# A change to a kernel

A Trainium2 kernel in raw Bass. Each change is traced through the code before it is run; then its result is given, and at the end why.

## The inputs

From the reference program:

~~~python
kernel_name = 'mk_early_fusion_d1_tok_img1024_r4_8daf4b'
~~~

The reference program's inputs, by name, type and shape:

~~~text
x: float32 [32, 3, 96, 96]
txt: float32 [32, 32, 256]
L0_tok_ln1_g: float32 [768]
L0_tok_ln1_b: float32 [768]
L0_tok_W_proj: float32 [768, 256]
L0_tok_b_proj: float32 [256]
L0_tok_ln2_g: float32 [256]
L0_tok_ln2_b: float32 [256]
L0_tok_cls_token: float32 [1, 1, 256]
L0_tok_pos_emb: float32 [1, 37, 256]
L0_attn_q_w: float32 [16, 64, 256]
L0_attn_q_b: float32 [16, 1, 64]
L0_attn_k_w: float32 [16, 64, 256]
L0_attn_k_b: float32 [16, 1, 64]
L0_attn_v_w: float32 [16, 64, 256]
L0_attn_v_b: float32 [16, 1, 64]
L0_attn_l_w: float32 [256, 1024]
L0_attn_l_b: float32 [1, 256]
L0_ffn_w_g: float32 [256, 8]
L0_ffn_c_fc: float32 [8, 256, 1024]
L0_ffn_c_proj: float32 [8, 1024, 256]
~~~

## The kernel

This version passes the check below. Parts that the changes do not touch are left out, as marked.

~~~python
from contextlib import ExitStack
import concourse.bass as bass
from concourse import mybir
F32 = mybir.dt.float32
F32R = mybir.dt.float32r
BF16 = mybir.dt.bfloat16
I32 = mybir.dt.int32
U32 = mybir.dt.uint32
ALU = mybir.AluOpType
ACT = mybir.ActivationFunctionType
AX = mybir.AxisListType.X
BATCH, SEQ, D = 32, 69, 256
NPATCH, NTXT, PD = 36, 32, 768
HEADS, HD = 16, 64
NEXP, FF, TOPK = 8, 1024, 2
# ... lines 16 to 20 left out
KD = D // 128
KP = PD // 128
KF = FF // 128
PAIRS = HEADS // 2
PT = BATCH * NPATCH // 128
PIECE = 3 * HEADS * HD // 6
VALUE_PIECES = (0, 4)
PAIR_PIECES = (1, 2, 3, 5)
A_LN = 3
PBUF = 5
WARM = 4
NOW = 3
BPG = 4
GROUPS = BATCH // BPG
GT = BPG * SEQ
TPG = 3
TR = GT // TPG
TILES = GROUPS * TPG
NQKV = 3 * PAIRS
VCOLS = PIECE
VTILES = 2 * TPG
UNITS = 2 * BPG
BANKS = 5
EARLY = 4
LEAD = 2
RING = 4
EACH = 2 * BPG
ALL = UNITS * GROUPS
ROW = D + 1 + NEXP
# ... lines 50 to 56 left out
PICKS = 11
# ... lines 58 to 86 left out
VALUE_RUNS = [[run for run in runs(0, SEQ) if run[3] == t] for t in range(TPG)]
def pair_columns(u, j):
    at = PAIR_PIECES[u // 2] * PIECE + (2 * (u % 2) + j) * 128
    return slice(at, at + 128)
# ... lines 91 to 97 stand in the diff
    def of(self, f):
        if self.k is None:
            return f(self.i)
        return self.k * (f(self.i + self.span) - f(self.i)) + f(self.i)
# ... lines 102 to 110 left out
def wait(eng, sem, step, f):
    assert step.k is None or f(step.i) >= 0
    if step.k is not None or f(step.i) > 0:
        eng.wait_ge(sem, step.of(f))
def wait_apart(eng, sem, step, f):
    wait(eng, sem, step, f)
    if step.k is not None:
        eng.nop(nofuse=True)
# ... lines 119 to 126 stand in the diff
              ("table", last, 0)]
    return {use: (n % BANKS, n // BANKS + 1) for n, use in enumerate(order)}
# ... lines 129 to 137 stand in the diff
    blocks = [("qkv", m + LEAD, j) for j in range(2)] if m + LEAD < ALL else []
# ... lines 139 to 144 stand in the diff
    if g >= 1 and u == 2:
        uses += [("ytr", g - 1, n) for n in range(2)]
    uses += [("value", n, 0) for n in value_tiles(m)]
    if g >= 1 and u == (7 if g + 1 < GROUPS else 6):
        uses += [("rank", g - 1, 0)]
    if g >= 1 and u in (0, 1):
        uses += [("proj", g - 1, u)]
    if g >= 2 and u == 3:
# ... lines 153 to 160 stand in the diff
    USE = bank_uses()
    x2_dram = nc.dram_tensor("token_rows", (TOKENS, ROW), F32, kind="Internal").ap()
    ctx = ExitStack()
    with ctx:
        def sb(name, shape, dt=F32, stack=ctx):
            return stack.enter_context(nc.sbuf_tensor(name, shape, dt))
        def sem(name):
            return ctx.enter_context(nc.semaphore(name))
# ... lines 169 to 175 stand in the diff
        rows = held[0:TR, :].rearrange("p (t d) -> p t d", d=D)
        xg = [held[0:XR, i * XT * ROW:(i + 1) * XT * ROW].rearrange("p (t n) -> p t n", n=ROW) for i in range(2)]
        ids = sb("ids", [TR, TILES, 1], I32)
        parts_of = sb("parts_of", [TR, TILES, PARTS])
# ... lines 180 to 184 left out
        minus1 = sb("minus1", [128, TPG])
# ... lines 186 to 190 left out
        sent = sb("sent", [TR, TPG, ROW])
# ... lines 192 to 198 left out
        e_gap = sb("e_gap", [TR, TPG])
        denom = sb("denom", [TR, TPG])
        prob = sb("prob", [TR, TOPK, TPG])
        part = sb("part", [TR, TOPK, TPG, NEXP])
        chosen = sb("chosen", [TR, TPG, TOPK, NEXP])
# ... lines 204 to 219 left out
        bmem = ctx.enter_context(ExitStack())
# ... lines 221 to 223 left out
        wl_lo = sb("wl_lo", [128, PAIRS, D], F32R, bmem)
        qk_all = sb("qk_all", [128, RING, 2, GT], F32, bmem)
        qkv = [qk_all[:, i, :, :] for i in range(RING)]
        with ExitStack() as rmem:
            raw0 = sb("raw0", [128, PAIRS * D + KP * D + 3 * PD], F32, rmem)
# ... lines 229 to 235 stand in the diff
        bq_sb = sb("bq_sb", [128, 2 * PAIRS], F32, bmem)
        bv_sb = sb("bv_sb", [TR, HEADS * HD], F32, bmem)
        bl_sb = sb("bl_sb", [128, KD], F32, bmem)
        wg_sb = sb("wg_sb", [128, KD, NEXP], F32, bmem)
        wg_mid = sb("wg_mid", [128, KD, NEXP], F32, bmem)
        part_of = sb("part_of", [128, 128], F32, bmem)
        z_stat = sb("z_stat", [128, 6], F32, bmem)
# ... lines 243 to 250 stand in the diff
            pT_lo0 = sb("pT_lo0", [128, KP, 128], F32R, amem)
            a_stat = sb("a_stat", [128, 2, 6], F32, amem)
# ... lines 253 to 261 left out
            spin = sb("spin", [128, D], BF16, amem)
        flat0 = raw0[:, :]
# ... lines 264 to 270 stand in the diff
        wp_raw = flat0[:, at:at + KP * D].rearrange("p (k n) -> p k n", k=KP)
        at += KP * D
# ... lines 273 to 276 left out
        with ExitStack() as smem:
# ... lines 278 to 283 left out
            m_mv = sb("m_mv", [TR, TPG, 2], F32, smem)
            m_rs = sb("m_rs", [TR, TPG], F32, smem)
# ... lines 286 to 305 left out
        s_const, s_wp, s_gain, s_bp, s_small, s_wll, s_pos, s_ident, s_class, s_text = (
            sem(n) for n in ("s_const", "s_wp", "s_gain", "s_bp", "s_small", "s_wll", "s_pos", "s_ident", "s_class", "s_text"))
        s_texts = sem("s_texts")
        s_wql = [sem(f"s_wql{i}") for i in range(6)]
        s_patch = [sem(f"s_patch{i}") for i in range(PBUF)]
        s_rows = [sem(f"s_rows{i}") for i in range(4)]
        s_spin, s_zeros, s_half, s_masks, s_n_rs, s_m_rs = (
            sem(n) for n in ("s_spin", "s_zeros", "s_half", "s_masks", "s_n_rs", "s_m_rs"))
        s_a_ln, s_a_std, s_z_rs, s_turned, s_stat, s_pT, s_pT_hi, s_pT_lo, s_z, s_z1, s_z_ln, s_zmul, s_zrow = (
            sem(n) for n in ("s_a_ln", "s_a_std", "s_z_rs", "s_turned", "s_stat", "s_pT", "s_pT_hi", "s_pT_lo", "s_z", "s_z1", "s_z_ln",
                             "s_zmul", "s_zrow"))
        s_wp_hi, s_wp_lo, s_wq_hi, s_wq_lo, s_wq_lo2, s_wl_hi, s_wl_lo, s_gb, s_cs, s_sums = (
            sem(n) for n in ("s_wp_hi", "s_wp_lo", "s_wq_hi", "s_wq_lo", "s_wq_lo2", "s_wl_hi", "s_wl_lo", "s_gb", "s_cs", "s_sums"))
        s_full = [sem(f"s_full{i}") for i in range(BANKS)]
        s_free = [sem(f"s_free{i}") for i in range(BANKS)]
        s_h, s_n_ln, s_xn, s_xT_hi, s_xT_lo = (sem(n) for n in ("s_h", "s_n_ln", "s_xn", "s_xT_hi", "s_xT_lo"))
# ... lines 322 to 328 stand in the diff
                             "s_prob", "s_ids", "s_sent"))
# ... lines 330 to 336 stand in the diff
        s_xe, s_xe_hi, s_xe_lo, s_mid, s_gelu, s_act_hi, s_act_lo, s_y, s_yrow, s_added = (
            sem(n) for n in ("s_xe", "s_xe_hi", "s_xe_lo", "s_mid", "s_gelu", "s_act_hi", "s_act_lo", "s_y", "s_yrow", "s_added"))
        y_banks = [lone[0], lone[1], pair[0][:, 0, :], pair[0][:, 1, :], lone[0], lone[1]]
        def use(kind, step, shift, c):
            bank = USE[(kind, step.i + shift, c)][0]
# ... lines 342 to 347 left out
        def _(sp):
            def load_patch(i):
                sp.dma_start(patch[i], patches[i]).then_inc(s_patch[i], 16)
            def load_wq(n):
                w = slice(n * PIECE, (n + 1) * PIECE)
                sp.dma_start(wq_raw[:, :, w], w_qkv.rearrange("(k p) n -> p k n", p=128)[:, :, w]).then_inc(s_wql[n], 16)
            def move_rows(i):
                sp.wait_ge(s_zrow, i + 1)
                for n, m, t, r in PATCH_RUNS[i]:
                    sp.dma_start(rows[r:r + m, t, :], z_row[i % 4][n:n + m, :]).then_inc(s_rows[i % 4], 16)
            sp.dma_start(ident[:, :], ident_in).then_inc(s_ident, 16)
            load_patch(0)
            sp.dma_start(wp_raw, w_proj.rearrange("(k p) n -> p k n", p=128)).then_inc(s_wp, 16)
# ... lines 361 to 396 left out
            sp.dma_start(parts_of[:, :, :], id_parts).then_inc(s_parts, 16)
            move_rows(PT - 1)
            out_tile = out.rearrange("(t p) d -> p t d", p=TR)
            def store_h(g):
                sp.wait_ge(s_h2, g + 1)
                sp.dma_start(out_tile[:, g * TPG:(g + 1) * TPG, :], h2[:, :, :]).then_inc(s_h2_out, 16)
            def move_values(n):
                g, k = divmod(n, VTILES)
                h, t = divmod(k, TPG)
                if g >= 1 and t == 0:
                    sp.wait_ge(s_val, UNITS * (g - 1) + (h + 1) * UNITS // 2)
                if n == TPG:
                    sp.wait_ge(s_wq_lo, 6)
                    sp.wait_ge(s_wq_lo2, 6)
# ... lines 411 to 425 stand in the diff
                sp.dma_start(raw_pj[:, :, :], c_proj[e].rearrange("o (k p) n -> p (o k) n", p=128)).then_inc(s_pjl, 16)
            bank, n = USE[("qkv", ALL - 1, 1)]
            sp.wait_ge(s_full[bank], n)
# ... lines 429 to 432 left out
            sp.wait_ge(s_ids, GROUPS)
            sp.wait_ge(s_x2, GROUPS)
            sp.dma_start(x2_tile[:, t, 0:D + 1], sent[:, :, 0:D + 1]).then_inc(s_last, 16)
            sp.wait_ge(s_prob, 6 * (GROUPS - 1) + 3)
            sp.dma_start(x2_tile[:, t, D + 1:], sent[:, :, D + 1:]).then_inc(s_last, 16)
            store_h(GROUPS - 1)
            def stage_d(st):
                if st.i + 1 < NEXP:
                    nxt = st.of(lambda i: i + 1)
                    if st.i == 0 and st.k is None:
                        sp.wait_ge(s_xg[0][1], 16 * XT // 2)
                    wait_apart(sp, s_fc_lo, st, lambda i: 4 * (i + 1))
                    load_fc(bass.ds(nxt, 1))
                    wait_apart(sp, s_pj_lo, st, lambda i: 4 * (i + 1))
                    load_pj(bass.ds(nxt, 1))
            sweep(sp, stage_d, NEXP, 1, 1, 2)
            sp.wait_ge(s_h2_out, 16 * GROUPS)
            sp.wait_ge(s_added, 16 * XT * NEXP)
        @block.gpsimd
        def _(pool):
# ... lines 453 to 480 left out
            def root(rs, st, ready, f, done):
                wait(pool, ready, st, f)
                pool.tensor_tensor(rs, rs, half[0:rs.shape[0], 0:rs.shape[1]], ALU.pow).then_inc(done, 1)
# ... lines 484 to 498 left out
            def low_wq(n):
                w = slice(n * PIECE, (n + 1) * PIECE)
                pool.wait_ge(s_wq_hi, n + 1)
                pool.tensor_tensor(wq_lo[:, 0, w], wq_raw[:, 0, w], f32(wq_hi[:, 0, w]), ALU.subtract).then_inc(s_wq_lo, 1)
# ... lines 503 to 505 left out
            def root_in(st, shift):
                root(n_rs[:, :], st, s_n_ln, lambda i: 3 * (i + shift + 1), s_n_rs)
# ... lines 508 to 537 left out
            def root_mid(st, shift):
                if st.i + shift >= 1:
                    wait_apart(pool, s_sent, st, lambda i: 16 * (i + shift))
                root(m_rs[:, :], st, s_m_ln, lambda i: 3 * (i + shift + 1), s_m_rs)
                g = st.of(lambda i: i + shift)
                t = slice(g * TPG, (g + 1) * TPG) if st.k is None else bass.ds(g * TPG, TPG)
                pool.tensor_copy(sent[:, :, D:D + 1].bitcast(I32), ids[:, t, :]).then_inc(s_ids, 1)
            def widen(st, shift):
                wait(pool, s_pick, st, lambda i: PICKS * (i + shift + 1))
                pool.tensor_tensor(gap[:, :], best[:, 1, :], best[:, 0, :], ALU.subtract).then_inc(s_gap, 1)
            def weigh_values(m):
# ... lines 549 to 555 stand in the diff
                    pool.wait_ge(s_ctx, m - 1)
                v = value_rows[h][:, :, :, n * 128:(n + 1) * 128]
                for k in range(2):
                    done = pool.tensor_tensor(
# ... lines 560 to 564 left out
            def weigh(st, shift):
                def before(n):
                    wait(pool, s_prob, st, lambda i: 6 * (i + shift) + n)
                wait(pool, s_egap, st, lambda i: i + shift + 1)
                pool.tensor_tensor(denom[:, :], e_gap[:, :], minus1[0:TR, :], ALU.subtract).then_inc(s_prob, 1)
                before(1)
                pool.tensor_tensor(prob[:, 0, :], denom[:, :], minus1[0:TR, :], ALU.pow).then_inc(s_prob, 1)
                before(2)
                pool.tensor_tensor(prob[:, 1, :], prob[:, 0, :], e_gap[:, :], ALU.mult).then_inc(s_prob, 1)
                before(3)
                for k in range(TOPK):
                    pool.tensor_tensor(part[:, k, :, :], chosen[:, :, k, :],
                                       prob[:, k, :].unsqueeze(2).broadcast_to([TR, TPG, NEXP]), ALU.mult).then_inc(s_prob, 1)
                before(5)
                pool.tensor_tensor(sent[:, :, D + 1:], part[:, 0, :, :], part[:, 1, :, :], ALU.add).then_inc(s_prob, 1)
            def store_x2(st, shift):
                wait(pool, s_prob, st, lambda i: 6 * (i + shift + 1))
                wait(pool, s_ids, st, lambda i: i + shift + 1)
                wait_apart(pool, s_x2, st, lambda i: i + shift + 1)
                g = st.of(lambda i: i + shift)
                pool.dma_start(x2_tile[:, bass.ds(g * TPG, TPG), :], sent[:, :, :]).then_inc(s_sent, 16)
            def spread(st, shift):
                def before(n):
                    wait(pool, s_spread, st, lambda i: SPREAD * (i + shift) + n)
# ... lines 589 to 600 left out
                if st.i + shift >= 1:
                    bank, nth = use("table", st, shift - 1, 0)
                    wait(pool, s_free[bank], st, nth)
                pool.tensor_tensor(in_spot[:, :, :, :],
                                   chosen[:, :, :, :].rearrange("p t k e -> p (t k) e").unsqueeze(3)
# ... lines 606 to 635 stand in the diff
                weigh_values(UNITS * g + 1)
                weigh_values(UNITS * g + 2)
                if before:
                    root_mid(st, -1)
                weigh_values(UNITS * g + 3)
                if g == 0:
                    rows_here(PT - 1)
                if g + 2 < GROUPS:
                    add_positions(st, 2)
                if g == 0:
                    pool.wait_ge(s_masks, 13)
# ... lines 647 to 652 stand in the diff
                if more:
                    weigh_values(UNITS * g + 7)
                if before:
# ... lines 656 to 660 left out
            pool.wait_ge(s_h2, GROUPS - 3)
            for i in range(2):
# ... lines 663 to 669 stand in the diff
                p = (st.i + shift) % 2
                if st.k is not None or st.i + shift > 0:
                    pool.memset(xg[p][:, :, D:D + 1].bitcast(I32), FAR).then_inc(s_blank, 1)
# ... lines 673 to 680 left out
            pool.wait_ge(s_sent, 16 * (GROUPS - 1))
            pool.wait_ge(s_last, 32)
# ... lines 683 to 697 left out
        def _(act):
# ... lines 699 to 710 left out
            def scale_rows(i):
                z = z_row[i % 4][:, :]
                act.wait_ge(s_z1, i + 1)
                act.wait_ge(s_z_rs, i + 1)
                act.activation(z, z, ACT.Copy, scale=z_rs[i % 2][:, 0:1]).then_inc(s_zmul, 1)
# ... lines 716 to 723 left out
            def put_qkv(m, j):
# ... lines 725 to 727 left out
                act.activation(qkv[m % RING][:, j, :], shared[bank][:, 0:GT], ACT.Identity,
                               bias=bq_sb[:, c:c + 1]).then_inc(s_free[bank], 1)
# ... lines 730 to 742 left out
            def put_y(st, shift, blocks=range(KD)):
                for c in blocks:
                    bank, nth = use("proj", st, shift, c)
                    wait(act, s_full[bank], st, nth)
                    act.activation(yT[:, c, :], shared[bank][:, 0:GT], ACT.Identity,
                                   bias=bl_sb[:, c:c + 1]).then_inc(s_free[bank], 1)
# ... lines 749 to 759 left out
            for k in range(KP):
                act.activation(wp_hi[:, k, :], wp_raw[:, k, :], ACT.Copy, scale=g1_sb[:, k:k + 1]).then_inc(s_wp_hi, 1)
            for i in range(PT):
# ... lines 763 to 775 left out
                if i == 5:
                    act.dma_start(bq_sb[:, :], b_qkv).then_inc(s_const, 16)
                    act.dma_start(bv_sb[:, :], b_v.broadcast_to([TR, HEADS * HD])).then_inc(s_const, 16)
# ... lines 779 to 782 left out
                if i >= PT - 2:
                    act.wait_ge(s_wll, 16)
                    w = slice((i - PT + 2) * 4, (i - PT + 3) * 4)
                    act.activation(wl_hi[:, w, :], wl_raw[:, w, :], ACT.Copy).then_inc(s_wl_hi, 1)
            act.wait_ge(s_const, 64)
            for m in range(LEAD):
                for j in range(2):
                    put_qkv(m, j)
                if m == 0:
                    scale_rows(PT - 1)
            put_exp(Step(-1), UNITS - 1)
            def take_rows():
                act.wait_ge(s_m_ln, 3 * (GROUPS - 1) + 1)
                for n, (a, b) in enumerate(((0, 1), (1, TPG))):
                    bank, nth = USE[("ytr", GROUPS - 1, n)]
                    copied = act.activation(h2[:, a:b, :], shared[bank][0:TR, 0:(b - a) * D].rearrange("p (t d) -> p t d", d=D),
                                            ACT.Copy).then_inc(s_free[bank], 1)
                bank, nth = USE[("ytr", GROUPS - 1, 0)]
                act.wait_ge(s_free[bank], nth)
                bank, nth = USE[("ytr", GROUPS - 1, 1)]
                act.wait_ge(s_free[bank], nth)
                act.sem_inc(s_h2, 1)
            def unit(m):
                g, u = divmod(m, UNITS)
                if m >= 1:
# ... lines 808 to 814 stand in the diff
                if m + LEAD < ALL:
                    put_qkv(m + LEAD, 0)
                    put_qkv(m + LEAD, 1)
# ... lines 818 to 821 left out
            for m in range(ALL):
                unit(m)
# ... lines 824 to 830 stand in the diff
                w = slice(q * FF // 4, (q + 1) * FF // 4)
# ... lines 832 to 846 left out
            def put_first(h):
                a, b = HALVES[h]
                for c in range(KD):
                    act.wait_ge(s_xe, KD * h + c + 1)
                    act.activation(xe_hi[:, c, a:b], (vt_ps, ct_ps)[c][:, 0:b - a], ACT.Copy).then_inc(s_xe_hi, 1)
# ... lines 852 to 881 left out
        def _(dve):
# ... lines 883 to 921 left out
            def norm_in(st, shift):
                src = rows_of(st, shift)
                wait(dve, s_h, st, lambda i: i + shift + 1)
                for t in range(TPG):
                    stats = dve.bn_stats(n_stat[:, t, :], src[t])
                stats.then_inc(s_n_ln, 1)
                wait_apart(dve, s_n_ln, st, lambda i: 3 * (i + shift) + 1)
                for t in range(TPG):
                    stats = dve.bn_aggr(n_mv[:, t, :], n_stat[:, t, :])
                stats.then_inc(s_n_ln, 1)
                wait(dve, s_n_ln, st, lambda i: 3 * (i + shift) + 2)
                dve.tensor_scalar(n_rs[:, :], n_mv[:, :, 1], EPS, None, ALU.add).then_inc(s_n_ln, 1)
# ... lines 934 to 944 left out
            def low_xT(st, shift):
                for c in range(KD):
                    bank, nth = use("xt", st, shift, c)
                    wait(dve, s_xT_hi, st, lambda i: KD * (i + shift) + c + 1)
                    dve.tensor_tensor(xT_lo[(st.i + shift) % 2][:, c, :], shared[bank][:, 0:GT],
                                      f32(xT_hi[(st.i + shift) % 2][:, c, :]), ALU.subtract)\
                        .then_inc(s_xT_lo, 1)
                    dve.wait_ge(s_xT_lo, st.of(lambda i: KD * (i + shift) + c + 1))
                    dve.sem_inc(s_free[bank], 1)
# ... lines 954 to 963 left out
            def sum_exp(st, u):
                wait(dve, s_exp, st, lambda i: UNITS * i + u + 1)
                dve.tensor_reduce(zsum[:, :], expo[u % 2][:, :, :], AX, ALU.add).then_inc(s_zs, 1)
                wait(dve, s_zs, st, lambda i: UNITS * i + u + 1)
                wait(dve, s_val, st, lambda i: UNITS * i + u - 1)
# ... lines 969 to 975 stand in the diff
                dve.wait_ge(s_val, ALL - 1)
                v = value_rows[1][:, :, :, 3 * 128:]
                for k in range(2):
                    done = dve.tensor_tensor(
                        vals[u % 2][:, 4 * k:4 * k + 4, :].rearrange("s (b e) d -> s b e d", e=2),
                        v[:, k, :, :].rearrange("s b (e d) -> s b e d", e=2),
                        zinv[u % 2][:, :].rearrange("s (e k b) -> s k b e", e=2, k=2)[:, k, :, :].unsqueeze(3)
                        .broadcast_to([SEQ, 2, 2, HD]), ALU.mult)
# ... lines 984 to 995 stand in the diff
                dve.tensor_tensor(ctx_lo[st.i % 2][:, u, :], ct_ps[:, 0:GT], f32(ctx_hi[st.i % 2][:, u, :]), ALU.subtract).then_inc(s_c_lo, 1)
            def middle_gates():
                bank, nth = USE[("mean", 0, 0)]
                dve.wait_ge(s_full[bank], nth)
                dve.tensor_tensor(wg_mid[:, :, :], wg_sb[:, :, :],
                                  shared[bank][:, 0:NEXP].unsqueeze(1).broadcast_to([128, KD, NEXP]), ALU.subtract)\
                    .then_inc(s_free[bank], 1)
            def norm_last():
                last = GROUPS - 1
# ... lines 1005 to 1010 left out
                stats.then_inc(s_m_ln, 1)
                dve.wait_ge(s_m_ln, 3 * last + 1)
                for t in range(TPG):
                    stats = dve.bn_aggr(m_mv[:, t, :], m_stat[:, t, :])
                stats.then_inc(s_m_ln, 1)
# ... lines 1016 to 1021 stand in the diff
                g = st.of(lambda i: i + shift)
                parts = ((0, 1), (1, TPG))
                for n, (a, b) in enumerate(parts):
# ... lines 1025 to 1027 left out
                    dve.tensor_tensor(h2[:, a:b, :], shared[bank][0:TR, 0:(b - a) * D].rearrange("p (t d) -> p t d", d=D),
                                      src, ALU.add).then_inc(s_free[bank], 1)
            def norm_mid(st, shift):
                for n in range(2):
                    bank, nth = use("ytr", st, shift, n)
                    wait(dve, s_free[bank], st, nth)
                dve.sem_inc(s_h2, 1)
                for t in range(TPG):
                    stats = dve.bn_stats(m_stat[:, t, :], h2[:, t, :])
                stats.then_inc(s_m_ln, 1)
                wait_apart(dve, s_m_ln, st, lambda i: 3 * (i + shift) + 1)
                for t in range(TPG):
                    stats = dve.bn_aggr(m_mv[:, t, :], m_stat[:, t, :])
                stats.then_inc(s_m_ln, 1)
                wait(dve, s_m_ln, st, lambda i: 3 * (i + shift) + 2)
                dve.tensor_scalar(m_rs[:, :], m_mv[:, :, 1], EPS, None, ALU.add).then_inc(s_m_ln, 1)
            def norm_mid_end(st, shift):
                wait(dve, s_m_rs, st, lambda i: i + shift + 1)
                wait(dve, s_h2, st, lambda i: i + shift + 1)
                for t in range(TPG):
                    done = dve.tensor_scalar(sent[:, t, 0:D], h2[:, t, :], m_mv[:, t, 0:1], m_rs[:, t:t + 1],
                                             ALU.subtract, ALU.mult)
                done.then_inc(s_x2, 1)
# ... lines 1051 to 1057 left out
            def pick(st, shift, k):
# ... lines 1059 to 1063 left out
                def before(n):
                    wait(dve, s_pick, st, lambda i: PICKS * (i + shift) + n)
# ... lines 1066 to 1099 left out
            def put_place(st, shift):
                every_choice = [TR, TPG * TOPK, XT + 1]
                def before(n):
                    wait(dve, s_place, st, lambda i: PLACED * (i + shift) + n)
# ... lines 1104 to 1113 left out
            def put_row(st, shift):
                bank, nth = use("rank", st, shift, 0)
                def before(n):
                    wait(dve, s_place, st, lambda i: PLACED * (i + shift) + n)
# ... lines 1118 to 1131 left out
            def low_wq(n):
                w = slice(n * PIECE, (n + 1) * PIECE)
                dve.wait_ge(s_wq_hi, n + 1)
                dve.tensor_tensor(wq_lo[:, 1, w], wq_raw[:, 1, w], f32(wq_hi[:, 1, w]), ALU.subtract).then_inc(s_wq_lo2, 1)
# ... lines 1136 to 1138 left out
            dve.tensor_scalar(gain_bias[:, :, 0], g1_sb[:, :], -1.0, None, ALU.mult).then_inc(s_gb, 1)
            dve.tensor_copy(gain_bias[:, :, 1], b1_sb[:, :]).then_inc(s_gb, 1)
            for k in range(KP):
                dve.wait_ge(s_wp_hi, k + 1)
                dve.scalar_tensor_tensor(wp_lo[:, k, :], wp_raw[:, k, :], g1_sb[:, k:k + 1], f32(wp_hi[:, k, :]),
                                         ALU.mult, ALU.subtract).then_inc(s_wp_lo, 1)
# ... lines 1145 to 1147 left out
            dve.tensor_tensor(sums[:, :], lone[1][0:2, 0:D], bp_sb[:, :], ALU.add).then_inc(s_sums, 1)
            for i in range(PT):
# ... lines 1150 to 1159 left out
                if i == PT - 1:
                    low_xT(Step(0), 0)
# ... lines 1162 to 1170 stand in the diff
                more, before = g + 1 < GROUPS, g >= 1
                if m == 0:
                    dve.wait_ge(s_masks, 13)
                if u == 2 and g == 0:
                    middle_gates()
                if u == 0 and g >= 2:
# ... lines 1177 to 1184 stand in the diff
                if m >= 1:
# ... lines 1186 to 1205 stand in the diff
                    residual(st, -1)
# ... lines 1207 to 1221 stand in the diff
                    take_counts(st, -1)
                    put_place(st, -1)
# ... lines 1224 to 1226 left out
            last = Step(GROUPS)
            low_ctx(Step(GROUPS - 1), UNITS - 1)
            add_table(last, -2)
            norm_last()
# ... lines 1231 to 1237 stand in the diff
            put_row(last, -1)
            wide = [XR, NEXP, XT]
            dve.tensor_tensor(second[:, :, :], place_of[:, :, :], carry[:, 0:NEXP].unsqueeze(2).broadcast_to(wide), ALU.is_ge)\
# ... lines 1241 to 1243 left out
            dve.wait_ge(s_free[bank], nth)
# ... lines 1245 to 1247 left out
            dve.tensor_tensor(second[:, :, :], second[:, :, :], token[:, NEXP:, :], ALU.mult).then_inc(s_found, 1)
# ... lines 1249 to 1257 left out
            def low_fc(st, shift, q):
                wait(dve, s_fc_hi, st, lambda i: 4 * (i + shift) + q + 1)
                w = slice(q * FF // 4, (q + 1) * FF // 4)
                dve.tensor_tensor(fc_lo[:, :, w], raw_fc[:, :, w], f32(fc_hi[:, :, w]), ALU.subtract).then_inc(s_fc_lo, 1)
# ... lines 1262 to 1295 left out
            def stage_d(st):
# ... lines 1297 to 1316 left out
                more = st.i + 1 < NEXP
# ... lines 1318 to 1334 left out
        def _(pe):
# ... lines 1336 to 1366 left out
            def project(i):
# ... lines 1368 to 1378 left out
                pe.matmul(lone[p][:, 0:D], stat_row[p][:, :], sums[:, :], start=False, stop=True).then_inc(s_z, 1)
            def free(st, kind, shift, c):
                bank, nth = use(kind, st, shift, c)
                wait(pe, s_free[bank], st, lambda i: nth(i) - 1)
                return bank
            def taken(st, kind, shift, blocks):
                for bank in range(BANKS):
                    mine = [c for c in blocks if USE[(kind, st.i + shift, c)][0] == bank]
                    if mine:
                        wait(pe, s_free[bank], st, lambda i: USE[(kind, i + shift, mine[-1])][1])
            def turn_x(st, shift, blocks=range(KD)):
                wait(pe, s_xn, st, lambda i: i + shift + 1)
                for c in blocks:
                    bank = free(st, "xt", shift, c)
                    for t in range(TPG):
                        done = pe.transpose(shared[bank][:, t * TR:(t + 1) * TR], xn[:, t, c * 128:(c + 1) * 128],
                                            ident[0:TR, 0:TR])
                    done.then_inc(s_full[bank], 1)
            def project_qkv(m, j):
                g, u = divmod(m, UNITS)
                if u == 0 and j == 0:
                    pe.wait_ge(s_xT_lo, KD * (g + 1))
                if g == 0 and j == 0:
# ... lines 1402 to 1409 stand in the diff
                w = pair_columns(u, j)
                x_hi, x_lo = xT_hi[g % 2], xT_lo[g % 2]
                three(shared[bank][:, 0:GT], [(wq_hi[:, k, w], wq_lo[:, k, w], x_hi[:, k, :], x_lo[:, k, :])
                                              for k in range(KD)]).then_inc(s_full[bank], 1)
            def projected(m, blocks):
                for j in blocks:
                    bank, nth = USE[("qkv", m, j)]
                    pe.wait_ge(s_free[bank], nth)
            def project_values(n):
                g, k = divmod(n, VTILES)
                h, t = divmod(k, TPG)
# ... lines 1421 to 1426 stand in the diff
                    pe.wait_ge(s_wq_lo, VALUE_PIECES[h] + 1)
                    pe.wait_ge(s_wq_lo2, VALUE_PIECES[h] + 1)
                r, w = slice(t * TR, (t + 1) * TR), value_columns(h)
                x_hi, x_lo = xT_hi[g % 2], xT_lo[g % 2]
                three(shared[bank][0:TR, 0:VCOLS], [(x_hi[:, k, r], x_lo[:, k, r], wq_hi[:, k, w], wq_lo[:, k, w])
                                                    for k in range(KD)]).then_inc(s_full[bank], 1)
# ... lines 1433 to 1541 left out
            for i in range(PT):
# ... lines 1543 to 1546 left out
                if i == PT - 1:
                    turn_x(Step(0), 0)
# ... lines 1549 to 1560 stand in the diff
                g, u = divmod(m, UNITS)
                st = Step(g)
                more, before, blocks = g + 1 < GROUPS, g >= 1, m + LEAD < ALL
# ... lines 1564 to 1566 left out
                    score(m + 1)
                if u == 4 and before:
# ... lines 1569 to 1574 stand in the diff
                    project_last(range(3, 6))
                if blocks:
                    project_qkv(m + LEAD, 0)
                    project_qkv(m + LEAD, 1)
# ... lines 1579 to 1584 left out
                if u in (0, 1) and before:
                    project_out(g - 1, u)
                if u == 3 and g >= 2:
# ... lines 1588 to 1595 stand in the diff
            context(Step(GROUPS - 1), UNITS - 1)
            project_last(range(UNITS - 2, UNITS - 1))
# ... lines 1598 to 1635 left out
            def expand(f, h):
                a, b = HALVES[h]
                w = slice(f * 128, (f + 1) * 128)
                return three(pair[f % 2][:, h, 0:b - a],
                             [(fc_hi[:, k, w], fc_lo[:, k, w], xe_hi[:, k, a:b], xe_lo[:, k, a:b]) for k in range(KD)])
            def expand_first(f):
# ... lines 1642 to 1648 stand in the diff
                pe.matmul(pair[0][:, 0, 0:D], fc_hi[:, 0, 0:128], fc_hi[:, 0, 0:D], start=True, stop=True)
            pe.wait_ge(s_xe_lo, KD)
# ... lines 1651 to 1724 left out
~~~

## The check

Each version is built for the chip and then run in the instruction-level simulator with its race detector on. The run must end, and the outputs must be finite and agree with the reference within bounds. A version can fail by a data race, a semaphore race, a deadlock, NaN or inf, wrong values, a read of memory that it has not written, or a refusal by the build. The simulator fills memory that was never written with NaN and refuses most reads of bytes that still belong to an earlier tile.

## Change 1, to the kernel above

~~~diff
--- before.py
+++ after.py
@@ -91,7 +91,7 @@
 def value_columns(h):
     return slice(VALUE_PIECES[h] * PIECE, (VALUE_PIECES[h] + 1) * PIECE)
 def landed(n, p):
-    return 16 * sum(len(VALUE_RUNS[i % TPG]) for i in range(p, n, 2))
+    return 16 * sum(len(VALUE_RUNS[i % TPG]) for i in range(p, n, TPG))
 class Step:
     def __init__(self, i, k=None, span=1):
         self.i, self.k, self.span = i, k, span
@@ -119,8 +119,7 @@
 def bank_uses():
     last = GROUPS - 1
     order = [("xt", 0, c) for c in range(KD)]
-    for m in range(LEAD):
-        order += [("qkv", m, 0), ("qkv", m, 1), ("value", m, 0)]
+    order += [("value", n, 0) for n in range(TPG)] + [("qkv", m, j) for m in range(LEAD) for j in range(2)]
     for m in range(ALL):
         order += unit_uses(m)
     order += [("table", last - 1, 0), ("ytr", last, 0), ("ytr", last, 1), ("logit", last, 0), ("rank", last, 0),
@@ -129,9 +128,9 @@
 def value_tiles(m):
     g, u = divmod(m, UNITS)
     n = VTILES * g
-    tiles = {1: [n + 3], 2: [n + 4, n + 5], 5: [n + 6], 6: [n + 7, n + 8]}.get(u, [])
-    if m == 0:
-        tiles = [2]
+    tiles = {0: [n + 5], 3: [n + 6], 4: [n + 7], 5: [n + 8], 6: [n + 9], 7: [n + 10]}.get(u, [])
+    if m < TPG:
+        tiles = [TPG + m]
     return [i for i in tiles if i < VTILES * GROUPS]
 def unit_uses(m):
     g, u = divmod(m, UNITS)
@@ -139,6 +138,8 @@
     uses = []
     if g >= 1:
         uses += {4: [("x2t", g - 1, c) for c in range(KD)], 5: [("logit", g - 1, 0)]}.get(u, [])
+    if g + 1 < GROUPS and u == 2:
+        uses += [("xt", g + 1, c) for c in range(KD)]
     if m == ALL - 2:
         uses += [("proj", g, c) for c in range(KD)]
     uses += blocks
@@ -153,8 +154,6 @@
         uses += [("table", g - 2, 0)]
     if g == 0 and u == 1:
         uses += [("mean", 0, 0)]
-    if g + 1 < GROUPS and u == 4:
-        uses += [("xt", g + 1, c) for c in range(KD)]
     return uses
 def program(nc, patches, txt, ln1_g, ln1_b, w_proj, b_proj, ln2_g, ln2_b, cls, pos,
             w_qkv, b_qkv, b_v, w_l, b_l, w_g, c_fc, c_proj, ident_in, id_parts, out):
@@ -169,7 +168,7 @@
         pair = [ctx.enter_context(nc.psum_tensor(f"pair{i}", [128, 2, 512], F32)) for i in range(2)]
         lone = [ctx.enter_context(nc.psum_tensor(f"lone{i}", [128, 512], F32)) for i in range(2)]
         vt_ps = ctx.enter_context(nc.psum_tensor("vt_ps", [128, 512], F32))
-        shared = [pair[1][:, 0, :], pair[1][:, 1, :], lone[1], lone[0], vt_ps]
+        shared = [pair[1][:, 0, :], pair[1][:, 1, :], lone[1], vt_ps, lone[0]]
         ct_ps = ctx.enter_context(nc.psum_tensor("ct_ps", [128, 512], F32))
         ident = sb("ident", [128, 128])
         held = sb("held", [128, TILES * D])
@@ -229,7 +228,8 @@
         ctx1 = [sb(f"ctx1_{i}", [128, PAIRS, GT], F32R, bmem) for i in range(2)]
         h2 = sb("h2", [128, TPG, D], F32, bmem)[0:TR, :, :]
         yT = sb("yT", [128, KD, GT], F32, bmem)
-        sb("rest_of_raw0", [128, 152], F32, bmem)
+        fall = sb("fall", [TR, TPG], F32, bmem)
+        sb("rest_of_raw0", [128, 144], F32, bmem)
         raw1 = sb("raw1", [128, KD * NQKV * 128], F32, bmem)
         ctx0 = [sb(f"ctx0_{i}", [128, PAIRS, GT], F32R, bmem) for i in range(2)]
         ctx_hi, ctx_lo = [ctx0[0], ctx1[0]], [ctx0[1], ctx1[1]]
@@ -243,8 +243,8 @@
         z_mv = [sb(f"z_mv{i}", [128, 2], F32, bmem) for i in range(2)]
         z_rs = [sb(f"z_rs{i}", [128, 1], F32, bmem) for i in range(2)]
         z_row = [sb(f"z_row{i}", [128, D], F32, bmem) for i in range(4)]
-        g2_sb = sb("g2_sb", [128, D], F32, bmem)
-        b2_sb = sb("b2_sb", [128, D], F32, bmem)
+        gain_shift = sb("gain_shift", [128, 2 * D], F32, bmem)
+        g2_sb, b2_sb = gain_shift[:, 0:D], gain_shift[:, D:]
         bp_sb = sb("bp_sb", [2, D], F32, bmem)
         with ExitStack() as amem:
             pT_hi0 = sb("pT_hi0", [128, KP, 128], F32R, amem)
@@ -264,7 +264,7 @@
         qk_flat = qk_all[:, :, :, :].rearrange("p r c n -> p (r c n)")
         wq_raw = raw1[:, :].rearrange("p (k n) -> p k n", k=KD)
         value_rows = [wq_raw[0:SEQ, :, at:at + 2 * VCOLS].rearrange("s k (b n) -> s k b n", b=2) for at in (0, 4 * PIECE)]
-        value_tile = [wq_raw[0:TR, p, 2 * PIECE:2 * PIECE + VCOLS] for p in range(2)]
+        value_tile = [wq_raw[0:TR, p, 2 * PIECE:2 * PIECE + VCOLS] for p in range(2)] + [gain_shift[0:TR, :]]
         x2T = wq_raw[:, :, 3 * PIECE:3 * PIECE + GT]
         wl_raw = flat0[:, 0:PAIRS * D].rearrange("p (k n) -> p k n", k=PAIRS)
         at = PAIRS * D
@@ -322,7 +322,7 @@
         s_score, s_top, s_sub, s_exp, s_zs, s_zi, s_val, s_ctx, s_c_hi, s_c_lo = (
             sem(n) for n in ("s_score", "s_top", "s_sub", "s_exp", "s_zs", "s_zi", "s_val", "s_ctx", "s_c_hi", "s_c_lo"))
         s_begun = sem("s_begun")
-        s_moved = [sem(f"s_moved{i}") for i in range(2)]
+        s_moved = [sem(f"s_moved{i}") for i in range(TPG)]
         s_h2, s_h2_out, s_m_ln, s_x2 = (sem(n) for n in ("s_h2", "s_h2_out", "s_m_ln", "s_x2"))
         s_pick, s_place, s_found, s_found_ix, s_chosen, s_rank, s_gap, s_egap, s_prob, s_ids, s_sent = (
             sem(n) for n in ("s_pick", "s_place", "s_found", "s_found_ix", "s_chosen", "s_rank", "s_gap", "s_egap",
@@ -330,7 +330,8 @@
         s_reach, s_in_row, s_spread, s_blank, s_parts = (
             sem(n) for n in ("s_reach", "s_in_row", "s_spread", "s_blank", "s_parts"))
         s_half_mid, s_half_gelu, s_half_hi, s_half_lo = (sem(n) for n in ("s_half_mid", "s_half_gelu", "s_half_hi", "s_half_lo"))
-        s_part_of, s_wg_mid, s_last, s_denom, s_share = (sem(n) for n in ("s_part_of", "s_wg_mid", "s_last", "s_denom", "s_share"))
+        s_part_of, s_wg_mid, s_last, s_denom, s_share, s_fall = (
+            sem(n) for n in ("s_part_of", "s_wg_mid", "s_last", "s_denom", "s_share", "s_fall"))
         s_fcl, s_pjl, s_fc_hi, s_fc_lo, s_pj_hi, s_pj_lo = (
             sem(n) for n in ("s_fcl", "s_pjl", "s_fc_hi", "s_fc_lo", "s_pj_hi", "s_pj_lo"))
         s_xg = [[sem(f"s_xg{i}_{h}") for h in range(2)] for i in range(2)]
@@ -411,15 +412,18 @@
                 bank, nth = USE[("value", n, 0)]
                 sp.wait_ge(s_free[bank], nth)
                 for b, n0, r, _, m in VALUE_RUNS[t]:
-                    sp.dma_start(value_rows[h][n0:n0 + m, b // 2, b % 2, :], value_tile[n % 2][r:r + m, :])\
-                        .then_inc(s_moved[n % 2], 16)
+                    sp.dma_start(value_rows[h][n0:n0 + m, b // 2, b % 2, :], value_tile[t][r:r + m, :])\
+                        .then_inc(s_moved[t], 16)
             for n in range(TPG):
                 move_values(n)
             for g in range(GROUPS):
+                for n in range(VTILES * g + TPG, VTILES * (g + 1)):
+                    move_values(n)
                 if g >= 1:
                     store_h(g - 1)
-                for n in range(VTILES * g + TPG, min(VTILES * (g + 1) + TPG, VTILES * GROUPS)):
-                    move_values(n)
+                if g + 1 < GROUPS:
+                    for n in range(VTILES * (g + 1), VTILES * (g + 1) + TPG):
+                        move_values(n)
             def load_fc(e):
                 sp.dma_start(raw_fc[:, :, :], c_fc[e].rearrange("o (k p) n -> p (o k) n", p=128)).then_inc(s_fcl, 16)
             def load_pj(e):
@@ -549,7 +553,7 @@
                 g, u = divmod(m, UNITS)
                 h, n = divmod(u, UNITS // 2)
                 if n == 0:
-                    for p in range(2):
+                    for p in range(TPG):
                         pool.wait_ge(s_moved[p], landed(VTILES * g + (h + 1) * TPG, p))
                 pool.wait_ge(s_zi, m + 1)
                 if m >= 2:
@@ -606,30 +610,38 @@
                                    .broadcast_to([TR, TPG * TOPK, NEXP, PARTS * XT]),
                                    tile_id[:, :, :, :].rearrange("p c n s -> p c (n s)").unsqueeze(2)
                                    .broadcast_to([TR, TPG * TOPK, NEXP, PARTS * XT]), ALU.mult).then_inc(s_spread, 1)
+            def root_last():
+                last = GROUPS - 1
+                pool.wait_ge(s_m_ln, 3 * last + 2)
+                pool.tensor_tensor(fall[:, :], m_mv[:, :, 0], minus1[0:TR, :], ALU.mult).then_inc(s_fall, 1)
+                pool.wait_ge(s_sent, 16 * last)
+                root(m_rs[:, :], Step(GROUPS), s_m_ln, lambda i: 3 * i, s_m_rs)
+                pool.wait_ge(s_fall, 1)
+                pool.wait_ge(s_m_rs, GROUPS)
+                pool.tensor_tensor(fall[:, :], fall[:, :], m_rs[:, :], ALU.mult).then_inc(s_fall, 1)
+                pool.tensor_copy(sent[:, :, D:D + 1].bitcast(I32), ids[:, last * TPG:TILES, :]).then_inc(s_ids, 1)
             def weigh_last():
-                def before(n):
-                    pool.wait_ge(s_prob, 6 * (GROUPS - 1) + n)
-                pool.wait_ge(s_pick, PICKS * GROUPS)
+                last = GROUPS - 1
+                pool.wait_ge(s_pick, PICKS * last + 7)
                 pool.tensor_tensor(gap[:, :], best[:, 1, :], best[:, 0, :], ALU.subtract).then_inc(s_share, 1)
                 pool.wait_ge(s_share, 1)
                 pool.tensor_tensor(gap[:, :], gap[:, :], m_rs[:, :], ALU.mult).then_inc(s_gap, 1)
+                pool.wait_ge(s_pick, PICKS * GROUPS)
                 pool.wait_ge(s_egap, GROUPS)
-                pool.tensor_tensor(denom[:, :], e_gap[:, :], minus1[0:TR, :], ALU.subtract).then_inc(s_denom, 1)
+                pool.tensor_tensor(part[:, 1, :, :], chosen[:, :, 1, :],
+                                   e_gap[:, :].unsqueeze(2).broadcast_to([TR, TPG, NEXP]), ALU.mult).then_inc(s_prob, 1)
+                pool.wait_ge(s_prob, 6 * last + 1)
+                pool.tensor_tensor(part[:, 0, :, :], part[:, 1, :, :], chosen[:, :, 0, :], ALU.add).then_inc(s_prob, 1)
+                pool.wait_ge(s_prob, 6 * last + 2)
                 pool.wait_ge(s_denom, 2)
-                pool.tensor_tensor(prob[:, 1, :], prob[:, 0, :], e_gap[:, :], ALU.mult).then_inc(s_share, 1)
-                pool.wait_ge(s_share, 2)
-                for k in range(TOPK):
-                    pool.tensor_tensor(part[:, k, :, :], chosen[:, :, k, :],
-                                       prob[:, k, :].unsqueeze(2).broadcast_to([TR, TPG, NEXP]), ALU.mult).then_inc(s_prob, 1)
-                before(2)
-                pool.tensor_tensor(sent[:, :, D + 1:], part[:, 0, :, :], part[:, 1, :, :], ALU.add).then_inc(s_prob, 1)
+                pool.tensor_tensor(sent[:, :, D + 1:], part[:, 0, :, :],
+                                   prob[:, 0, :].unsqueeze(2).broadcast_to([TR, TPG, NEXP]), ALU.mult).then_inc(s_prob, 1)
             def stage_b(g):
                 st = Step(g)
                 more, before = g + 1 < GROUPS, g >= 1
                 weigh_values(UNITS * g)
-                if more:
+                if g == 0:
                     root_in(st, 1)
-                if g == 0:
                     low_wq(5)
                 if g >= 2:
                     spread(st, -2)
@@ -647,6 +659,8 @@
                     pool.wait_ge(s_parts, 16)
                 weigh_values(UNITS * g + 4)
                 weigh_values(UNITS * g + 5)
+                if g + 2 < GROUPS:
+                    root_in(st, 2)
                 weigh_values(UNITS * g + 6)
                 if before:
                     widen(st, -1)
@@ -663,7 +677,7 @@
                 pool.memset(xg[i][:, :, :], 0.0).then_inc(s_zeros, 1)
             pool.wait_ge(s_zeros, 3)
             pool.memset(xg[0][:, :, D:D + 1].bitcast(I32), FAR).then_inc(s_blank, 1)
-            root_mid(Step(GROUPS), -1)
+            root_last()
             weigh_last()
             spread(Step(GROUPS), -1)
             def fetch(st, shift):
@@ -808,7 +822,7 @@
                     put_ctx(Step((m - 1) // UNITS), (m - 1) % UNITS)
                 if g >= 1 and u in (1, 2):
                     put_y(Step(g), -1, range(u - 1, u))
-                if g + 1 < GROUPS and u == 5:
+                if g + 1 < GROUPS and u == 2:
                     put_xT(Step(g), 1)
                 if g >= 1 and u == 4:
                     put_x2T(Step(g), -1)
@@ -824,7 +838,14 @@
             put_ctx(Step(GROUPS - 1), UNITS - 1)
             put_y(Step(GROUPS), -1)
             take_rows()
+            def scale_last(t):
+                return act.activation(sent[:, t, 0:D], h2[:, t, :], ACT.Identity, bias=fall[:, t:t + 1], scale=m_rs[:, t:t + 1])
+            act.wait_ge(s_h2, GROUPS)
+            act.wait_ge(s_fall, 2)
+            scale_last(0)
+            scale_last(1)
             put_gap(Step(GROUPS), -1)
+            scale_last(2).then_inc(s_x2, 1)
             def split_fc(st, shift, q):
                 wait(act, s_fcl, st, lambda i: 16 * (i + shift + 1))
                 wait(act, s_mid, st, lambda i: KF * (i + shift))
@@ -969,7 +990,7 @@
                 dve.reciprocal(zinv[u % 2][:, :], zsum[:, :]).then_inc(s_zi, 1)
             def weigh_last_values():
                 u = UNITS - 1
-                for p in range(2):
+                for p in range(TPG):
                     dve.wait_ge(s_moved[p], landed(VTILES * GROUPS, p))
                 dve.wait_ge(s_zi, ALL)
                 dve.wait_ge(s_ctx, ALL - 2)
@@ -984,12 +1005,12 @@
                 done.then_inc(s_val, 1)
             def put_values(n):
                 g, k = divmod(n, VTILES)
-                h = k // TPG
+                h, t = divmod(k, TPG)
                 bank, nth = USE[("value", n, 0)]
                 dve.wait_ge(s_full[bank], nth)
-                if n >= 2:
-                    dve.wait_ge(s_moved[n % 2], landed(n - 1, n % 2))
-                dve.tensor_tensor(value_tile[n % 2], shared[bank][0:TR, 0:VCOLS], bv_sb[:, h * VCOLS:(h + 1) * VCOLS], ALU.add)\
+                if n >= TPG:
+                    dve.wait_ge(s_moved[t], landed(n - 1, t))
+                dve.tensor_tensor(value_tile[t], shared[bank][0:TR, 0:VCOLS], bv_sb[:, h * VCOLS:(h + 1) * VCOLS], ALU.add)\
                     .then_inc(s_free[bank], 1)
             def low_ctx(st, u):
                 wait(dve, s_c_hi, st, lambda i: UNITS * i + u + 1)
@@ -1016,6 +1037,8 @@
                 dve.wait_ge(s_m_ln, 3 * last + 2)
                 dve.tensor_scalar(m_rs[:, :], m_mv[:, :, 1], EPS, None, ALU.add).then_inc(s_m_ln, 1)
             def share_last():
+                dve.wait_ge(s_egap, GROUPS)
+                dve.tensor_scalar(denom[:, :], e_gap[:, :], 1.0, None, ALU.add).then_inc(s_denom, 1)
                 dve.wait_ge(s_denom, 1)
                 dve.reciprocal(prob[:, 0, :], denom[:, :]).then_inc(s_denom, 1)
             def residual(st, shift):
@@ -1162,9 +1185,9 @@
                 norm_z(i)
             dve.wait_ge(s_const, 64)
             dve.wait_ge(s_wq_lo, 3)
-            put_values(0)
+            for n in range(TPG):
+                put_values(n)
             take_max(Step(0), 0)
-            put_values(1)
             def unit(m):
                 g, u = divmod(m, UNITS)
                 st = Step(g)
@@ -1177,8 +1200,6 @@
                     take_counts(st, -2)
                 if u == 4 and g >= 2:
                     add_table(st, -2)
-                if u == 5 and more:
-                    low_xT(st, 1)
                 sum_exp(st, u)
                 if m == ALL - 1:
                     weigh_last_values()
@@ -1186,20 +1207,24 @@
                     low_ctx(Step((m - 1) // UNITS), (m - 1) % UNITS)
                 if m + 1 < ALL:
                     take_max(Step((m + 1) // UNITS), (m + 1) % UNITS)
-                n = VTILES * g
-                for i in {2: [3], 3: [5], 6: [6], 7: [8]}.get(u, []):
-                    if n + i < VTILES * GROUPS:
-                        put_values(n + i)
+                if m >= 1:
+                    for n in value_tiles(m - 1):
+                        put_values(n)
+                if u == 2 and more:
+                    low_xT(st, 1)
                 if u == 0 and g >= 2:
                     put_place(st, -2)
                 if u == 1 and g >= 2:
                     put_row(st, -2)
-                if u == 0 and more:
+                if m == 0:
                     norm_in(st, 1)
                 if u == 1 and more:
                     norm_in_end(st, 1)
-                if m + NOW < 6:
-                    low_wq(m + NOW)
+                if m == 0:
+                    low_wq(NOW)
+                if m == 1:
+                    low_wq(NOW + 1)
+                    low_wq(NOW + 2)
                 if u in (3, 5) and g == 0:
                     low_wl(u // 2 - 1)
                 if u == 2 and before:
@@ -1207,15 +1232,11 @@
                     norm_mid(st, -1)
                 if u == 3 and before:
                     norm_mid_end(st, -1)
-                if m == 0:
-                    put_values(2)
-                if u == 2:
-                    put_values(n + 4)
+                if u == 5 and g + 2 < GROUPS:
+                    norm_in(st, 2)
                 if u == 5 and before:
                     put_logits(st, -1)
                     pick(st, -1, 0)
-                if u == 6 and more:
-                    put_values(n + 7)
                 if u == (6 if more else 5) and before:
                     pick(st, -1, 1)
                 if u == 7 and before and not more:
@@ -1231,7 +1252,6 @@
             put_logits(last, -1)
             pick(last, -1, 0)
             pick(last, -1, 1)
-            norm_mid_end(last, -1)
             share_last()
             take_counts(last, -1)
             put_place(last, -1)
@@ -1402,8 +1422,6 @@
                     ready = PAIR_PIECES[u // 2] + 1
                     pe.wait_ge(s_wq_lo, ready)
                     pe.wait_ge(s_wq_lo2, ready)
-                if m == 0 and j < 2:
-                    pe.wait_ge(s_z1, PT - 1 + j)
                 bank, nth = USE[("qkv", m, j)]
                 if nth > 1:
                     pe.wait_ge(s_free[bank], nth - 1)
@@ -1421,6 +1439,8 @@
                 bank, nth = USE[("value", n, 0)]
                 if nth > 1:
                     pe.wait_ge(s_free[bank], nth - 1)
+                if n in (0, 2):
+                    pe.wait_ge(s_z1, PT - 1 + n // 2)
                 if k == 0:
                     pe.wait_ge(s_xT_lo, KD * (g + 1))
                 if g == 0 and t == 0:
@@ -1549,12 +1569,13 @@
                 project(i)
                 if 1 <= i <= NOW:
                     warm(WARM)
+            for n in range(TPG):
+                project_values(n)
             for m in range(LEAD):
                 if m:
                     score(0)
                 for j in range(2):
                     project_qkv(m, j)
-                project_values(m)
             pe.wait_ge(s_const, 64)
             pe.wait_ge(s_masks, 5)
             def unit(m):
@@ -1569,6 +1590,8 @@
                     turn_x2(st, -1)
                 if u == 5 and before:
                     logit(st, -1, "x2t", x2T, wg_sb)
+                if u == 2 and more:
+                    turn_x(st, 1)
                 if m == ALL - 2:
                     project_last(range(3))
                 if m == ALL - 1:
@@ -1588,8 +1611,6 @@
                     tabulate(st, -2)
                 if u == 1 and g == 0:
                     average_gates()
-                if u == 4 and more:
-                    turn_x(st, 1)
             for m in range(ALL):
                 unit(m)
             last = Step(GROUPS)
@@ -1642,7 +1663,7 @@
                 if f >= 2:
                     pe.wait_ge(s_half_gelu, f - 1)
                 expand(f, 0).then_inc(s_half_mid, 1)
-            pe.wait_ge(s_free[4], max(nth for bank, nth in USE.values() if bank == 4))
+            pe.wait_ge(s_free[3], max(nth for bank, nth in USE.values() if bank == 3))
             turn_first(0)
             pe.wait_ge(s_fc_hi, 4)
             for _ in range(8):
~~~

### Trace

1. Hunks in order.
- `landed` strides by TPG (3).
- `bank_uses` puts value tiles 0, 1, 2 right after xt, then qkv for m = 0, 1.
- `value_tiles` gives m = 0, 1, 2 the tiles 3, 4, 5, and later units 0, 3, 4, 5, 6, 7 one tile each.
- `unit_uses` moves xt from u 4 to the head of u 2.
- `shared` swaps `lone[0]` and `vt_ps` (banks 4 and 3).
- `fall` (12 bytes, padding cut) is added; `g2_sb`/`b2_sb` become views of `gain_shift`, which is also the third `value_tile`.
- `s_moved` has three entries; `s_fall` is new.
- SP reorders `move_values` around `store_h`.
- Pool: three `s_moved` waits, `root_last`, a rewritten `weigh_last`, and `root_in` for g+2 after unit 5.
- ACT: `put_xT` at u 2, and `scale_last` on `sent`.
- DVE: `put_values` by t, put one unit after projection; `low_xT` at u 2; `low_wq` regrouped; `norm_in` moved; `share_last` makes `denom`; `norm_mid_end(last)` removed.
- PE: `s_z1` waits moved to value tiles, values 0 to 2 first, `turn_x` at u 2, final wait on bank 3.

2. `landed`. For n = 3, t = 0, `put_values` waits `landed(2, 0)`, which sums i = 0 only, the previous holder of tile 0. For n = 5, t = 2, `landed(4, 2)` sums i = 2. Pool at g = 0, h = 0 waits `landed(3, p)`, one tile for each p. Tile n+3 is written only after tile n has landed, so a count cannot be filled by a later DMA. This closes on `dve.wait_ge(s_moved[t], landed(n - 1, t))`.

3. First banks: xt 0 and 1, value 0 in bank 2 (`lone[1]`), value 1 in bank 3 (`vt_ps`), value 2 in bank 4 (`lone[0]`). The last projections used the two lone banks. PE waits `s_z1` at PT-1 for n = 0 and PT for n = 2. Tile 8 is even and tile 7 odd, so the swap matches the waits if `p` is i % 2. The line that sets `p` is left out.

4. Value tile order across units. At m = 0 PE's share is tile 3, at m = 1 tile 4, at m = 2 tile 5, then u 3 to 7 give tiles 6 to 10 and m = 8 gives tile 11. Each tile below 48 appears once. DVE puts `value_tiles(m - 1)` in unit m, matching this list. Tile 6 needs xT of group 1, now turned at u 2, before u 3.

5. Do the waits for tile 3 still have someone to satisfy them? For n = 3: g = 0, k = 3, h = 1, t = 0. In `project_values`, `if g == 0 and t == 0:` is true, so PE executes `pe.wait_ge(s_wq_lo, VALUE_PIECES[h] + 1)` and `pe.wait_ge(s_wq_lo2, VALUE_PIECES[h] + 1)`. `VALUE_PIECES = (0, 4)`, so both want 5.

`s_wq_lo2` is raised by DVE's `low_wq(n)`, once per piece. The removed lines `if m + NOW < 6: low_wq(m + NOW)` ran pieces 3, 4, 5 in units 0, 1, 2 with NOW = 3, so pieces 0 to 2 belong before the loop (those calls are left out). The new lines run piece 3 at m = 0, and pieces 4 and 5 at m = 1. After DVE's unit 0 the count is therefore 4, and the fifth increment comes from `low_wq(NOW + 1)` in unit 1.

6. What stands before that call on DVE in unit 1? In text order: `sum_exp(st, u)`, `low_ctx` for unit 0, `take_max` for unit 2, then

`if m >= 1: for n in value_tiles(m - 1): put_values(n)`

and only later `if m == 1: low_wq(NOW + 1)`. At m = 1, `value_tiles(0)` is `[3]`. `put_values(3)` begins with `dve.wait_ge(s_full[bank], nth)` for `USE[("value", 3, 0)]`.

Could an earlier user of that bank satisfy the wait? The order is xt 2, values 3, qkv 4, then unit 0: qkv(2, 0), qkv(2, 1), value 3. Value 3 has index 11, so bank 1 and nth = 3. The earlier bank 1 uses are index 1 (xt) and index 6 (qkv(0, 1)), giving a count of 2. The third increment is the one that ends `project_values(3)`.

So PE cannot raise it before `s_wq_lo2` reaches 5, and DVE cannot raise `s_wq_lo2` to 5 before PE raises it. A semaphore wait on DVE is in its own instruction stream, and `low_wq(4)` stands behind it. The cycle is closed.

7. Does it depend on where PE calls tile 3? The call lines are left out, but the wait is inside `project_values` itself, so any placement stalls there. If PE reaches it in unit 0, as the bank order says, DVE is caught even sooner, at `take_max` for unit 2 at the latest: it needs `score(2)`, which PE issues in unit 1. Either way no schedule escapes. In the earlier version tile 3 was put in unit 2, after `low_wq(4)` in unit 1; moving it forward while leaving piece 4 in unit 1 made the loop.

8. `gain_shift` as value tile 2. `put_values(2)` writes partitions 0 to 91 of both g2 and b2 after only `s_full`. `scale_rows(PT - 1)` on ACT runs after `put_qkv(0, ...)`, which PE now projects after value 2. If b2 is added to the last `z_row` after that scaling, nothing printed orders that read before the overwrite. The lines that read `g2_sb` and `b2_sb` are left out, so this remains only a possible race.

9. `turn_x` at u 2. ACT's write of `xT_hi[(g + 1) % 2]` follows `s_full` of xt. PE's last read of that buffer, for group g-1, was its unit 7 qkv, issued at u 5 of g-1. The Trainium skill's TensorE page says matmuls start and complete in program order, so that read is over. Group g+1's statistics come from `norm_in(st, 2)` one group earlier, with `root_in(st, 2)` after it on Pool, and m = 0 covers group 1.

10. The tail. `fall` is -mean, then times `m_rs`; ACT waits `s_fall` 2 and computes h2 * rs - mean * rs. Pool's sum `part[0] = part[1] + chosen[0]` times `prob[0]` gives the shares. `s_prob` rises by 3, as SP's `6 * (GROUPS - 1) + 3` expects. `s_x2` comes from `scale_last(2)`, the last of three in-order ACT instructions. Operands are all SBUF. No fault shows here, and the run does not reach it.

11. Weighing. The wait cycle over tile 3 (`s_wq_lo2` at 5 against `s_full[1]` at 3) is fixed by printed lines and met on every schedule at the start of the attention units. The `gain_shift` overwrite comes slightly earlier in time but rests on unseen readers, so it ranks below. The forecast is a hang, with DVE waiting in unit 1 or just before and PE at `project_values(3)`.

Verdict before the run: it deadlocks (chance of passing: 3 in 100).

### Result

The version failed with a data race.

~~~text
RaceCondition: Single-core race (core 0)
WRITE(gain_shift) without proper synchronization with prior op READ(gain_shift) which is Pool instruction #60, but this WRITE is only synchronized with Pool instructions through #56.
Prior Instruction I-471 :  PL TensorTensor wait:S[s_zmul]>=8 out=[dt.float32@z_row3_set:[[256, 128], [1, 256]]] in=[dt.float32@z_row3_set:[[256, 128], [1, 256]], dt.float32@gain_shift_set+256:[[512, 128], [1, 256]]] op=AluOpType.add  update:S[s_zrow]++1
Current Instruction I-2635 : DVE TensorTensor wait:S[s_full4]>=1 out=[dt.float32@gain_shift_set:[[512, 92], [1, 512]]] in=[dt.float32@lone0_set:[[512, 92], [1, 512]], dt.float32@bv_sb_set:[[1024, 92], [1, 512]]] op=AluOpType.add  update:S[s_free4]++1
~~~

## Trying a fix

Step 8 found this race: Pool #60 reads `gain_shift+256` for `z_row3`, and `put_values(2)` overwrites it with Pool ordered only through #56. DVE needs `s_zrow` at `PT`, 9. The cycle of steps 5 to 7 is hidden behind it; piece 4 also moves to unit 0.

~~~diff
--- before.py
+++ after.py
@@ -1011,4 +1011,6 @@
                 if n >= TPG:
                     dve.wait_ge(s_moved[t], landed(n - 1, t))
+                if n == 2:
+                    dve.wait_ge(s_zrow, PT)
                 dve.tensor_tensor(value_tile[t], shared[bank][0:TR, 0:VCOLS], bv_sb[:, h * VCOLS:(h + 1) * VCOLS], ALU.add)\
                     .then_inc(s_free[bank], 1)
@@ -1223,6 +1225,6 @@
                 if m == 0:
                     low_wq(NOW)
+                    low_wq(NOW + 1)
                 if m == 1:
-                    low_wq(NOW + 1)
                     low_wq(NOW + 2)
                 if u in (3, 5) and g == 0:
~~~

`s_zrow` at 9 covers every row's shift. ACT's last `scale_rows` needs only `qkv(0, j)`, whose banks DVE frees in `low_xT`, so the new wait should close no cycle. Piece 4 now precedes `put_values(3)` and `take_max` for unit 2, which opens the hidden deadlock, provided `s_wq_hi` reaches 5 by then. That count, the parity of the lone banks and other left-out lines remain the risk; passing is somewhat likelier than not. Chance of passing: 66 in 100.

The patched version passed the check.

The run confirms that the two edits together pass; neither was tested alone, and the patched version was not run on a chip. The wait cures the race: each row's add ends before the overwrite. With it, DVE's value 2 and `take_max` for unit 0 stand behind the last row. The forecast's "needs only `qkv(0, j)`" is too narrow: `scale_rows` also waits for `s_z1` and `s_z_rs`. By the printed waits, piece 4 could instead go at the head of DVE's unit 1; that was not run, and it too rests on left-out lines.

## Why change 1 failed

The Trainium skill's architecture overview calls unsynced access to the same memory by independent engines a real hazard. An overwrite therefore has to be ordered after the last reader, for instance by a wait on the semaphore which that reader raises, or on one that is raised only after that reader has ended, or through a chain of waits that starts from either. Before the change the LN2 gain and shift had buffers of their own, which no value tile used, so no such wait was needed.

The second fault's rule is that an engine must not wait for a result whose producer needs a count that the same engine raises only later in its own stream.

A chip could be harmed by the race: a late add would use value data as the LN2 shift (not run).

The trace in hindsight. Step 8 found the place but closed it as "only a possible race", and step 11 ranked it below the hang because it "rests on unseen readers". The printed order already spoke for it: `scale_rows` raises `s_zmul` and `move_rows` waits for `s_zrow`, so a further operation on the row lies between. None of the waits printed just ahead of the overwrite is on `s_zrow`: they were `s_z1`, `s_xT_lo`, `s_wq_lo` and `s_wq_lo2` on PE and, on DVE, `s_const`, `s_wq_lo` and `s_full`. Step 11 itself put the overwrite earlier in time, and the race detector stopped the run there. Step 8 also looked only at the last row; the reported pair belongs to row 7.

The cycle of steps 5 to 7 was not met in the failing run. It follows from the printed waits if, as is likely, the left-out lines lower only pieces 0 to 2 on DVE. The patched version does not have it, because both pieces 3 and 4 are lowered at m = 0.

To carry over. When a change reuses a constant's buffer as staging, look for a wait, before the first overwrite, on the semaphore that its last reader raises, or on one that is raised only after that reader has ended; a semaphore from an earlier stage of the same chain (here `s_z1` instead of `s_zrow`) does not cover it.
